# A change to a kernel

A Trainium2 kernel in Tile. Each change is traced through the code before it is run; then its result is given, and at the end why.

## The inputs

From the reference program:

~~~python
kernel_name = 'mk_gnn_resnorm_d2_gnn_r8_920a73'
~~~

The reference program's inputs, by name, type and shape:

~~~text
x: float32 [6250, 160]
src: int32 [200000]
dst: int32 [200000]
edge_attr_10: float32 [200000, 10]
edge_attr_4: float32 [200000, 4]
node_vec1: float32 [6250, 1]
L0_gnn_W1: float32 [64, 64]
L0_gnn_W2: float32 [32, 64]
L0_gnn_W3: float32 [64, 32]
L0_gnn_W4: float32 [32, 32]
L0_gnn_W5: float32 [32, 32]
L0_gnn_Ws: float32 [64, 64]
L0_gnn_Wv: float32 [32, 32]
L1_gnn_W_si0: float32 [64, 64]
L1_gnn_W_si1: float32 [32, 32]
L1_gnn_W_l1_0: float32 [64, 64]
L1_gnn_W_l1_1: float32 [32, 32]
L1_gnn_W_l2_00: float32 [64, 64]
L1_gnn_W_l2_10: float32 [32, 64]
L1_gnn_W_l2_01: float32 [64, 32]
L1_gnn_W_l2_11: float32 [32, 32]
L1_gnn_W_fc1: float32 [10, 100]
L1_gnn_W_fc2: float32 [100, 192]
~~~

## The kernel

This version passes the check below.

~~~python
import math
from contextlib import ExitStack
import concourse.bass as bass
import concourse.tile as tile
from concourse import bass_isa, mybir
from concourse.bass import ds
from concourse.masks import make_identity
from concourse._compat import with_exitstack
F32 = mybir.dt.float32
BF16 = mybir.dt.bfloat16
I32 = mybir.dt.int32
AF = mybir.ActivationFunctionType
ALU = mybir.AluOpType
AX = mybir.AxisListType
PSUM = bass.MemoryType.PSUM
P = 128
N = 6250
E = 200000
D = 160
M0, M1 = 64, 32
J = 4
CH = P * J
NCH = -(-E // CH)
NB = -(-N // P)
EPS = 1e-5
UNROLL = 4
C0 = 1.0 / math.sqrt(M0 + M1)
C1 = math.sqrt(3.0 / (M0 + 2 * M1))
INV3 = 1.0 / math.sqrt(3.0)
INV6 = 1.0 / math.sqrt(6.0)
LIN_S = 1.0 / math.sqrt(M0)
LIN_V = 1.0 / math.sqrt(M1)
FC_SCALE = math.sqrt(2.0) / math.sqrt(10.0) / math.sqrt(100.0)
L2_SCALE = 0.5 / math.sqrt(M0 + M1) / math.sqrt(16.0)
W = 32
NW = N + W + 2
HALF = 312
NWIN = HALF + 2 * (NCH - HALF)
WIDTHS = ((3, 32), (128, 16), (208, 24), (HALF, 32), (NCH, 24))
GRING = 8
PREPARE = 8
def expected(node, sign):
    f = math.sqrt(min(1.0, node / N))
    return (E * f + sign * 5.0 * math.sqrt(E * f * (1.0 - f))) / CH
def opening(b):
    return max(0, math.floor(expected(P * b, -1.0)))
def closing(b):
    return min(NCH - 1, math.ceil(expected(P * (b + 1), 1.0)) - 1)
def interleaved():
    units, groups = HALF // 8, list(range(HALF, NCH, 4))
    order = []
    for u in range(units):
        order += range(8 * u, 8 * u + 8)
        while len(groups) > 3 and (17 - (len(groups) - 3) + 1) * units <= (u + 1) * 18:
            order += range(groups[0], min(groups.pop(0) + 4, NCH))
    for g in groups:
        order += range(g, min(g + 4, NCH))
    return order
ORDER = interleaved()
POS = {c: i for i, c in enumerate(ORDER)}
LATE = next(b for b in range(NB) if opening(b) >= HALF)
def closings():
    last = -3
    at = {}
    for i, b in sorted((max(POS[c] for c in range(opening(b), closing(b) + 1)), b) for b in range(NB)):
        last = at[b] = max(i, last + 3)
    return at
CLOSE = closings()
def floor_of(c):
    done = [b for b in range(NB) if CLOSE[b] < POS[c]]
    near = [b for b in done if (b >= LATE) == (c >= HALF)] or [b for b in done if b < LATE]
    return P * (max(near) + 1) if near else 0
def windows(c):
    return (c,) if c < HALF else (HALF + 2 * (c - HALF), HALF + 2 * (c - HALF) + 1)
def width(c):
    return next(w for end, w in WIDTHS if c < end)
@with_exitstack
def gnn_kernel(ctx: ExitStack, tc: tile.TileContext, x, src, dst, ea, sh, avec,
               w1t, w2t, w3t, w4t, w5t, ws, wv, wsi0, wsi1, wl10, wl11,
               w00, w10, w01, w11, wfc1, wfc2, out):
    nc = tc.nc
    weights = (w1t, w2t, w3t, w4t, w5t, ws, wv, wsi0, wsi1, wl10, wl11, w00, w10, w01, w11, wfc1, wfc2)
    keep = ctx.enter_context(tc.tile_pool(name="keep", bufs=1))
    rel = keep.tile([P, NCH, J], F32, name="rel")
    srcs = keep.tile([P, NCH, J], I32, name="srcs")
    low = keep.tile([1, NWIN + 1], I32, name="low")
    fits = keep.tile([1, 1], I32, name="fits")
    ident = keep.tile([P, P], F32, name="ident")
    iota = keep.tile([P, W], F32, name="iota")
    early = keep.tile([P, 2, J, D], F32, name="early")
    ahead = {}
    with tc.manual_schedule(), tc.tile_pool(name="ends", bufs=1) as ep:
        dsts = ep.tile([P, NCH, J], I32, name="dsts")
        closed = ep.tile([1, NWIN], F32, name="closed")
        wide = ep.tile([1, NWIN], F32, name="wide")
        def fill(row, chunk, end, value):
            if chunk < end:
                nc.vector.memset(row[:, windows(chunk)[0]:windows(end - 1)[-1] + 1], float(value))
        begin = 0
        for c in range(1, NCH + 1):
            if c == NCH or floor_of(c) != floor_of(begin):
                fill(closed, begin, c, floor_of(begin))
                begin = c
        for (end, w), begin in zip(WIDTHS, (0,) + tuple(e for e, _ in WIDTHS)):
            fill(wide, begin, end, w)
        nc.scalar.dma_start(srcs, src)
        nc.sync.dma_start(dsts, dst)
        nc.gpsimd.iota(iota, pattern=[[1, W]], base=0, channel_multiplier=0,
                       allow_small_or_imprecise_dtypes=True)
        make_identity(nc, ident)
        ahead[0] = gathered(nc, early[:, 0], srcs, x, 0)
        nc.vector.tensor_copy(rel, dsts)
        mm = ep.tile([P, 2, NWIN], F32, name="mm")
        halves = [(slice(64 * h, 64 * h + 64), slice(HALF + h, NWIN, 2), slice(HALF, NCH)) for h in range(2)]
        parts = [(slice(0, P), slice(0, HALF), slice(0, HALF))] + halves
        nc.vector.memset(mm[:, :, HALF:NWIN], -2.0 * N)
        for rows, wins, chunks in parts:
            nc.vector.tensor_reduce(mm[rows, 0, wins], rel[rows, chunks, :], AX.X, ALU.max)
            nc.vector.tensor_reduce(mm[rows, 1, wins], rel[rows, chunks, :], AX.X, ALU.min)
            nc.vector.tensor_scalar(mm[rows, 1, wins], mm[rows, 1, wins], -1.0, None, op0=ALU.mult)
        mx = ep.tile([P, 2, NWIN], F32, name="mx")
        nc.gpsimd.partition_all_reduce(mx.rearrange("p a c -> p (a c)"), mm.rearrange("p a c -> p (a c)"),
                                       P, bass_isa.ReduceOp.max)
        ahead[1] = gathered(nc, early[:, 1], srcs, x, 1)
        nc.vector.memset(low, 0)
        lowf = ep.tile([1, NWIN], F32, name="lowf")
        nc.vector.tensor_scalar(lowf, mx[0:1, 1, :], -1.0, 0.0, op0=ALU.mult, op1=ALU.max)
        nc.vector.tensor_scalar(low[:, 0:NWIN], lowf, float(N), None, op0=ALU.min)
        far = ep.tile([1, 5], F32, name="far")
        span = ep.tile([1, NWIN], F32, name="span")
        nc.vector.tensor_add(span, mx[0:1, 0, :], mx[0:1, 1, :])
        nc.vector.tensor_sub(span, span, wide)
        nc.vector.tensor_reduce(far[:, 0:1], span, AX.X, ALU.max)
        for i, row in enumerate((mx[0:1, 0, 0:HALF], mx[0:1, 0, HALF:NWIN], mx[0:1, 1, :])):
            nc.vector.tensor_reduce(far[:, i + 1:i + 2], row, AX.X, ALU.max)
        nc.vector.tensor_add(closed, closed, mx[0:1, 1, :])
        nc.vector.tensor_reduce(far[:, 4:5], closed, AX.X, ALU.max)
        lim = ep.tile([1, 5], F32, name="lim")
        for i, v in enumerate((0, P * LATE, N + 1, 1, 1)):
            nc.vector.memset(lim[:, i:i + 1], float(v))
        nc.vector.tensor_tensor(far, far, lim, op=ALU.is_lt)
        nc.vector.tensor_reduce(fits, far, AX.X, ALU.min)
        for rows, wins, chunks in parts:
            n = chunks.stop - chunks.start
            nc.vector.tensor_tensor(rel[rows, chunks, :], rel[rows, chunks, :],
                                    mx[rows, 1, wins][:, :, None].to_broadcast([rows.stop - rows.start, n, J]),
                                    op=ALU.add)
    go = nc.values_load(fits[0:1, 0:1], min_val=0, max_val=1,
                        skip_runtime_bounds_check_because="a comparison's result")
    with tc.If(go > 0) as both:
        windowed(tc, x, srcs, rel, low, ident, iota, early, ahead, ea, sh, avec, *weights, out)
    with both.Else():
        general(tc, x, srcs, rel, dst, ea, sh, avec, *weights, out)
def gathered(nc, g, srcs, table, c):
    for j in range(J):
        nc.gpsimd.indirect_dma_start(out=g[:, j, :], out_offset=None, in_=table,
                                     in_offset=bass.IndirectOffsetOnAxis(ap=srcs[:, c, j:j + 1], axis=0))
    return g
@with_exitstack
def windowed(ctx: ExitStack, tc: tile.TileContext, x, srcs, rel, low, ident, iota, early, ahead, ea, sh, avec,
             w1t, w2t, w3t, w4t, w5t, ws, wv, wsi0, wsi1, wl10, wl11,
             w00, w10, w01, w11, wfc1, wfc2, out):
    nc = tc.nc
    const = ctx.enter_context(tc.tile_pool(name="const", bufs=1))
    dram = ctx.enter_context(tc.tile_pool(name="dram", bufs=1, space=bass.MemoryType.DRAM))
    ytab = dram.tile([N, D], F32, name="ytab")
    btab = dram.tile([N, D], F32, name="btab")
    acc = const.tile([P, 5, NW], F32, name="acc")
    bank = ctx.enter_context(tc.tile_pool(name="bank", bufs=1, space=PSUM)).tile([P, 512], F32, name="bank")
    ring = const.tile([P, 3, J, 4, W], F32, name="S")
    eps = const.tile([P, 1], F32, name="eps")
    nc.vector.memset(eps, EPS)
    zero = const.tile([P, 5], F32, name="zero")
    nc.vector.memset(zero, 0.0)
    a_sb = const.tile([P, NB], F32, name="a_sb")
    wb = const.tile([P, 5, D], F32, name="wb")
    wn = const.tile([P, 2 * D], F32, name="wn")
    wn2 = const.tile([M1, 2 * D], F32, name="wn2")
    wc = const.tile([P, 5, D], F32, name="wc")
    fc1 = const.tile([P, 100], F32, name="fc1")
    fc2 = const.tile([100, 192], F32, name="fc2")
    def clear(k):
        nc.scalar.activation(acc[:, k, :], zero[:, 0:1].to_broadcast([P, NW]), AF.Copy)
    def prepare(wp, wpp):
        nc.sync.dma_start(a_sb, avec)
        for w in (wb, wn, wn2, wc):
            nc.vector.memset(w, 0.0)
        for r in range(2):
            nc.sync.dma_start(fc1[64 * r:64 * r + 10, :], wfc1)
        nc.sync.dma_start(fc2, wfc2)
        wss = wp.tile([M0, M0], F32, name="wss")
        nc.sync.dma_start(wss, ws)
        wvs = wp.tile([M1, M1], F32, name="wvs")
        nc.sync.dma_start(wvs, wv)
        def product(name, wt, right, scale):
            k, m = wt.shape
            n = right.shape[1]
            ts = wp.tile([k, m], F32, name=name + "_t")
            nc.sync.dma_start(ts, wt)
            pp = wpp.tile([P, D], F32, name="ph")[:m, :n]
            nc.tensor.matmul(pp, ts, right, start=True, stop=True)
            r = wp.tile([m, n], F32, name=name + "_s")
            nc.scalar.activation(r, pp, AF.Copy, scale=scale)
            return r
        p1 = product("p1", w1t, wss, C0 * LIN_S)
        p2 = product("p2", w2t, wss, C0 * INV3 * LIN_S)
        p3 = product("p3", w3t, wvs, C1 * INV3 * LIN_V)
        p4 = product("p4", w4t, wvs, C1 * INV3 * LIN_V)
        p5 = product("p5", w5t, wvs, C1 * INV6 * LIN_V)
        def put(k, block, half, w, vec, sign=1.0):
            g, r = block, k
            cols = slice(0, M0) if vec is None else slice(M0 + M1 * vec, M0 + M1 * (vec + 1))
            nc.vector.tensor_scalar(wb[32 * r:32 * r + 32, g, cols], w[32 * half:32 * half + 32, :],
                                    sign, None, op0=ALU.mult)
        for half in range(2):
            put(0, half, half, p1, None)
            for i in range(3):
                put(i + 1, half, half, p3, i)
        for i in range(3):
            put(0, 2 + i, 0, p4, i)
            put(i + 1, 2 + i, 0, p2, None)
            put((i + 2) % 3 + 1, 2 + (i + 1) % 3, 0, p5, i)
            put((i + 1) % 3 + 1, 2 + (i + 2) % 3, 0, p5, i, -1.0)
        for o, (w_0, w_1) in enumerate(((wl10, wl11), (wsi0, wsi1))):
            nc.sync.dma_start(wn[0:M0, o * D:o * D + M0], w_0)
            for i in range(2):
                nc.sync.dma_start(wn[M0 + M1 * i:M0 + M1 * (i + 1),
                                     o * D + M0 + M1 * i:o * D + M0 + M1 * (i + 1)], w_1)
            nc.sync.dma_start(wn2[:, o * D + 128:o * D + 160], w_1)
        nc.vector.tensor_scalar(wn[0:M0, :], wn[0:M0, :], LIN_S, None, op0=ALU.mult)
        nc.vector.tensor_scalar(wn[M0:P, :], wn[M0:P, :], LIN_V, None, op0=ALU.mult)
        nc.vector.tensor_scalar(wn2, wn2, LIN_V, None, op0=ALU.mult)
        for i in range(3):
            v = slice(M0 + M1 * i, M0 + M1 * (i + 1))
            nc.sync.dma_start(wc[0:32, 2 + i, v], w11)
            for f in range(2):
                nc.sync.dma_start(wc[32 * i + 32:32 * i + 64, f, v], w01[32 * f:32 * f + 32, :])
            nc.sync.dma_start(wc[32 * i + 32:32 * i + 64, 2 + i, 0:M0], w10)
        for f in range(2):
            nc.sync.dma_start(wc[0:32, f, 0:M0], w00[32 * f:32 * f + 32, :])
        nc.vector.tensor_scalar(wc, wc, L2_SCALE, None, op0=ALU.mult)
        for i in range(3):
            w = wc[32 * i + 32:32 * i + 64, 2 + i, 0:M0]
            nc.vector.tensor_scalar(w, w, INV3, None, op0=ALU.mult)
    def sums(layer, table, gp, hp):
        with ExitStack() as s:
            wp = s.enter_context(tc.tile_pool(name=f"w{layer}", bufs=2))
            np_ = s.enter_context(tc.tile_pool(name=f"n{layer}", bufs=2))
            if not layer:
                pn = s.enter_context(tc.tile_pool(name="pn", bufs=1, space=PSUM))
                up = s.enter_context(tc.tile_pool(name="up", bufs=1))
            pa = s.enter_context(tc.tile_pool(name=f"pa{layer}", bufs=3 if layer else 4, space=PSUM))
            if layer:
                xp = s.enter_context(tc.tile_pool(name="xp", bufs=1))
                ph_ = s.enter_context(tc.tile_pool(name="ph", bufs=1, space=PSUM))
                pp = s.enter_context(tc.tile_pool(name="pp", bufs=2, space=PSUM))
            s.enter_context(tc.manual_schedule())
            G, S, SH, ET, H, M, PA, AT, RAW = {}, {}, {}, {}, {}, {}, {}, {}, {}
            def load(c):
                if layer or c not in ahead:
                    G[c] = gathered(nc, gp.tile([P, J, D], F32, name="g"), srcs, table, c)
                else:
                    G[c] = ahead.pop(c)
                if c % 4 == 0 and layer:
                    if POS[c] % 8 >= 4:
                        et = xp.tile([P, 2, CH], F32, name="et")
                    else:
                        et = early.rearrange("p a j d -> p (a j d)")
                        et = et[:, :2 * CH].rearrange("p (s e) -> p s e", s=2)
                    ET[c // 4] = et
                    for i in range(2):
                        if c + 4 <= NCH:
                            nc.sync.dma_start(et[64 * i:64 * i + 10, :, :],
                                              ea[:, c * CH:(c + 4) * CH].rearrange("f (s i e) -> f s i e", s=2, i=2)[:, :, i, :])
                        else:
                            for k in range(c + i, NCH, 2):
                                nc.sync.dma_start(et[64 * i:64 * i + 10, (k - c) // 2, :], ea[:, k * CH:(k + 1) * CH])
                for first, n in GROUPS:
                    if fetched[first] == POS[c]:
                        attributes(first, n)
            GROUPS = sorted(((a, min(32, end - a)) for begin, end in ((0, HALF), (HALF, NCH))
                             for a in range(begin, end, 32)), key=lambda g: POS[g[0]])
            fetched, last = {}, -2
            for first, n in GROUPS:
                fetched[first] = max(0, POS[first] - 8, last + 2)
                last = POS[first]
            def group(c):
                return c - (c - (c >= HALF) * HALF) % 32
            def attributes(first, n):
                raw = RAW[first] = hp.tile([P, 512], F32, name="raw")
                if n < 32:
                    nc.vector.memset(raw, 0.0)
                for q in range(4):
                    nc.sync.dma_start(raw[32 * q:32 * q + n, :],
                                      sh[first:first + n, 32 * q:32 * q + 32, :].rearrange("c p f -> c (p f)"))
            def turn(first):
                sht = SH[first] = hp.tile([P, 16, 32], F32, name="sh1" if first >= HALF else "sh0")
                nc.vector.transpose(sht, RAW.pop(first).rearrange("r (p f) -> r f p", f=16))
            def onehot(c):
                if group(c) == c:
                    turn(c)
                w = width(c)
                oh = bank[:, :J * W].rearrange("p (j n) -> p j n", n=W)
                nc.vector.tensor_tensor(oh[:, :, :w], iota[:, None, :w].to_broadcast([P, J, w]),
                                        rel[:, c, :, None].to_broadcast([P, J, w]), op=ALU.is_equal)
                S[c] = ring[:, POS[c] % 3]
                attr = SH[group(c)][:, :, c - group(c)].rearrange("p (j k) -> p j k", j=J)
                nc.vector.tensor_tensor(S[c][:, :, :, :w], oh[:, :, None, :w].to_broadcast([P, J, 4, w]),
                                        attr[:, :, :, None].to_broadcast([P, J, 4, w]), op=ALU.mult)
            def hidden(c):
                if c % 2 == 0:
                    ph = H["p"] = ph_.tile([100, 2, CH], F32, name="ph")
                    for i in range(min(2, NCH - c)):
                        g = 64 * i
                        nc.tensor.matmul(ph[:, i, :], fc1[g:g + 10, :], ET[c // 4][g:g + 10, c % 4 // 2, :],
                                         start=True, stop=True)
                H[c] = wp.tile([100, J, P], F32, name="h")
                nc.scalar.activation(H[c], H["p"][:, c % 2, :].rearrange("f (p j) -> f j p", j=J),
                                     AF.Relu, scale=FC_SCALE)
            def message(c):
                m = M[c] = wp.tile([P, J, 320], F32, name="m")
                h = H.pop(c)
                for q in range(0, J, 2):
                    pw = pp.tile([P, 2, 192], F32, name="pw")
                    for j in range(2):
                        nc.tensor.matmul(pw[:, j, :], h[:, q + j, :], fc2, start=True, stop=True)
                    y = G[c][:, q:q + 2, :]
                    mq = m[:, q:q + 2, :].rearrange("p j (a u) -> p j a u", a=2)
                    nc.vector.tensor_tensor(
                        mq[:, :, :, 0:64], pw[:, :, 0:128].rearrange("p j (a u) -> p j a u", a=2),
                        y[:, :, None, 0:64].to_broadcast([P, 2, 2, 64]), op=ALU.mult)
                    y1 = y[:, :, 64:160].rearrange("p j (d u) -> p j d u", d=3)
                    for a, w in ((0, 128), (1, 160)):
                        nc.vector.tensor_tensor(
                            mq[:, :, a, 64:160].rearrange("p j (d u) -> p j d u", d=3), y1,
                            pw[:, :, None, w:w + 32].to_broadcast([P, 2, 3, 32]), op=ALU.mult)
            def matmuls(c):
                one = S.pop(c)
                t = M.pop(c) if layer else G[c]
                n = t.shape[2]
                h = P // len(windows(c))
                PA[c] = [pa.tile([P, n + D], F32, name="ab") for w in windows(c)]
                for j in range(J):
                    for i, ab in enumerate(PA[c]):
                        nc.tensor.matmul(ab[:, :n], one[h * i:h * i + h, j, :, :], t[h * i:h * i + h, j, :],
                                         start=(j == 0), stop=(j == J - 1), skip_group_check=True)
                del G[c]
            def add(c):
                for w, ab in zip(windows(c), PA.pop(c)):
                    if w % 8 == 0:
                        n = min(8, NWIN - w)
                        _, AT[w // 8] = nc.values_load_multi_w_load_instructions(
                            low[0:1, w:w + n], engines=[mybir.EngineType.DVE], min_val=0, max_val=N,
                            skip_runtime_bounds_check_because="clamped on chip")
                    n = D * (layer + 1)
                    tr = ab[:, n:].rearrange("p (b f) -> p b f", f=W)
                    blocks = ab[:, :n].rearrange("p (l b f) -> p l b f", b=5, f=32)
                    if layer:
                        nc.vector.transpose(tr, blocks[:, 1])
                        nc.vector.transpose(tr[0:32], blocks[0:32, 0])
                    else:
                        nc.vector.transpose(tr, blocks[:, 0])
                    v = acc[:, :, ds(AT[w // 8][w % 8], width(c))]
                    nc.vector.tensor_tensor(v, v, tr[:, :, :width(c)], op=ALU.add)
            T = {}
            def rows(b):
                return min(P, N - b * P)
            def projected(name, pool, weights, b):
                r = rows(b)
                po = T[name, b] = pool.tile([P, D], F32, name=name)
                for g in range(5):
                    lhs = acc[:, g, b * P:b * P + r]
                    nc.tensor.matmul(po[:r], lhs, weights[:, g, :], start=(g == 0), stop=(g == 4))
            def deviation(b):
                r = rows(b)
                sd = T["sd", b] = np_.tile([P, 1], F32, name="sd")
                nc.scalar.activation(sd[:r], T["mv", b][:r, 1:2], AF.Sqrt, bias=eps[:r])
            def moments(b, z):
                r = rows(b)
                stats = np_.tile([P, 6], F32, name="stats")
                nc.vector.bn_stats(stats[:r], z[:r])
                mv = T["mv", b] = np_.tile([P, 2], F32, name="mv")
                nc.vector.bn_aggr(mv[:r], stats[:r])
            def normed(name, b):
                r = rows(b)
                rs = np_.tile([P, 1], F32, name="rs")
                nc.vector.reciprocal(rs[:r], T.pop(("sd", b))[:r])
                o = T[name, b] = T.pop(("z", b))
                nc.vector.tensor_scalar(o[:r], o[:r], T.pop(("mv", b))[:r, 0:1], rs[:r],
                                        op0=ALU.subtract, op1=ALU.mult)
            def rows_of(name, table, b):
                t = T[name, b] = np_.tile([P, D], F32, name=name)
                nc.sync.dma_start(t[:rows(b)], table[b * P:b * P + rows(b), :])
            def fetch(b):
                rows_of("xt", x, b)
            def project(b):
                projected("ph", pn, wb, b)
            def rectify(b):
                r = rows(b)
                rl = T["rl", b] = np_.tile([P, D], F32, name="rl")
                nc.scalar.activation(rl[:r], T.pop(("ph", b))[:r], AF.Relu)
                nc.scalar.activation(acc[:, :, b * P:b * P + r], zero[:, :, None].to_broadcast([P, 5, r]), AF.Copy)
            def residual(b):
                r = rows(b)
                z = T["z", b] = np_.tile([P, D], F32, name="z")
                nc.vector.scalar_tensor_tensor(z[:r], T.pop(("xt", b))[:r], 2.0, T.pop(("rl", b))[:r],
                                               op0=ALU.mult, op1=ALU.add)
                moments(b, z)
            def turned(b):
                r = rows(b)
                x1 = T["x1", b]
                xp = T["xp", b] = pn.tile([P, 2, P], F32, name="xp")
                nc.tensor.transpose(xp[:, 0, :r], x1[:r, 0:P], ident[:r, :r])
                nc.tensor.transpose(xp[:M1, 1, :r], x1[:r, P:D], ident[:r, :r])
            def kept(b):
                r = rows(b)
                xp = T.pop(("xp", b))
                xT = T["xT", b] = np_.tile([P, 2, P], F32, name="xT")
                nc.scalar.activation(xT[:, 0, :r], xp[:, 0, :r], AF.Copy)
                nc.scalar.activation(xT[:M1, 1, :r], xp[:M1, 1, :r], AF.Copy)
            def linear(b):
                r = rows(b)
                xT = T.pop(("xT", b))
                pl = T["pl", b] = pn.tile([P, 2 * D], F32, name="pl")
                nc.tensor.matmul(pl[:r], xT[:, 0, :r], wn, start=True, stop=False)
                nc.tensor.matmul(pl[:r], xT[:M1, 1, :r], wn2, start=False, stop=True)
            def written(b):
                r = rows(b)
                pl = T.pop(("pl", b))
                y = np_.tile([P, D], F32, name="y")
                nc.scalar.activation(y[:r], pl[:r, 0:D], AF.Copy, scale=a_sb[:r, b:b + 1])
                nc.scalar.dma_start(ytab[b * P:b * P + r, :], y[:r])
                base = np_.tile([P, D], F32, name="base")
                nc.vector.scalar_tensor_tensor(base[:r], pl[:r, D:2 * D], a_sb[:r, b:b + 1], T.pop(("x1", b))[:r],
                                               op0=ALU.mult, op1=ALU.add)
                nc.sync.dma_start(btab[b * P:b * P + r, :], base[:r])
            def fetch_base(b):
                rows_of("base", btab, b)
            def project_last(b):
                r = rows(b)
                po = T["po", b] = bank[:, J * W:J * W + D]
                for g in range(5):
                    lhs = acc[:, g, b * P:b * P + r]
                    nc.tensor.matmul(po[:r], lhs, wc[:, g, :], start=(g == 0), stop=(g == 4))
            def residual_last(b):
                r = rows(b)
                z = T["z", b] = np_.tile([P, D], F32, name="z")
                nc.vector.scalar_tensor_tensor(z[:r], T.pop(("po", b))[:r], a_sb[:r, b:b + 1],
                                               T.pop(("base", b))[:r], op0=ALU.mult, op1=ALU.add)
                moments(b, z)
            def sent(b):
                normed("o", b)
                nc.sync.dma_start(out[b * P:b * P + rows(b), :], T.pop(("o", b))[:rows(b)])
            if layer:
                stages = [(load, 0), (onehot, 1), (hidden, 1), (add, 4), (message, 2), (matmuls, 3)]
                parts = [(fetch_base, 3), (project_last, 5), (residual_last, 6), (deviation, 7), (sent, 8)]
            else:
                stages = [(load, 0), (onehot, 1), (add, 3), (matmuls, 2)]
                parts = [(fetch, 4), (project, 6), (rectify, 7), (residual, 8), (deviation, 9),
                         (lambda b: normed("x1", b), 10), (turned, 11), (kept, 12), (linear, 13), (written, 14)]
            for t in range(max(CLOSE.values()) + 16):
                for f, lag in stages:
                    if 0 <= t - lag < NCH:
                        f(ORDER[t - lag])
                for f, lag in reversed(parts):
                    for b in range(NB):
                        if CLOSE[b] == t - lag:
                            f(b)
                if not layer:
                    for k in range(2 * t, min(2 * t + 2, 5)):
                        clear(k)
                if not layer and t == PREPARE:
                    prepare(up, pn)
    with tc.tile_pool(name="g", bufs=GRING) as gp, tc.tile_pool(name="sh", bufs=1) as hp:
        sums(0, x, gp, hp)
        sums(1, ytab, gp, hp)
@with_exitstack
def general(ctx: ExitStack, tc: tile.TileContext, x, srcs, rel, dst, ea, sh, avec,
            w1t, w2t, w3t, w4t, w5t, ws, wv, wsi0, wsi1, wl10, wl11,
            w00, w10, w01, w11, wfc1, wfc2, out):
    nc = tc.nc
    const = ctx.enter_context(tc.tile_pool(name="any_const", bufs=1))
    dram = ctx.enter_context(tc.tile_pool(name="any_dram", bufs=1, space=bass.MemoryType.DRAM))
    ytab = dram.tile([N, D], F32, name="ytab")
    dsts = rel.bitcast(I32)
    nc.sync.dma_start(dsts, dst)
    a_sb = const.tile([P, NB], F32, name="a_sb")
    nc.sync.dma_start(a_sb, avec)
    ident = const.tile([P, P], F32, name="ident")
    make_identity(nc, ident)
    iota = const.tile([P, P], F32, name="iota")
    nc.gpsimd.iota(iota, pattern=[[1, P]], base=0, channel_multiplier=0,
                   allow_small_or_imprecise_dtypes=True)
    blk = const.tile([P, NB], F32, name="blk")
    nc.gpsimd.iota(blk, pattern=[[P, NB]], base=0, channel_multiplier=0,
                   allow_small_or_imprecise_dtypes=True)
    zl = const.tile([P, P], BF16, name="zl")
    nc.vector.memset(zl, 0.0)
    zr = const.tile([P, 512], BF16, name="zr")
    nc.vector.memset(zr, 0.0)
    eps = const.tile([P, 1], F32, name="eps")
    nc.vector.memset(eps, EPS)
    bnd = const.tile([1, 2, NB], I32, name="bnd")
    with tc.tile_pool(name="any_rng", bufs=1) as rp, tc.tile_pool(name="any_rngp", bufs=1, space=PSUM) as rpp:
        dstf = rp.tile([P, NCH, J], F32, name="dstf")
        nc.vector.tensor_copy(dstf, dsts)
        mm = rp.tile([P, 2, NCH], F32, name="mm")
        nc.vector.tensor_reduce(mm[:, 0, :], dstf, AX.X, ALU.max)
        nc.vector.tensor_reduce(mm[:, 1, :], dstf, AX.X, ALU.min)
        nc.vector.tensor_scalar(mm[:, 1, :], mm[:, 1, :], -1.0, None, op0=ALU.mult)
        mx = rp.tile([P, 2, NCH], F32, name="mx")
        nc.gpsimd.partition_all_reduce(mx.rearrange("p a c -> p (a c)"), mm.rearrange("p a c -> p (a c)"),
                                       P, bass_isa.ReduceOp.max)
        ends = rp.tile([P, 2], F32, name="ends")
        nc.gpsimd.iota(ends[:, 0:1], pattern=[[0, 1]], base=0, channel_multiplier=P,
                       allow_small_or_imprecise_dtypes=True)
        nc.vector.tensor_scalar(ends[:, 1:2], ends[:, 0:1], -1.0, float(-P), op0=ALU.mult, op1=ALU.add)
        cs = rp.tile([P, 2, NCH], F32, name="cs")
        nc.gpsimd.iota(cs[:, 0, :], pattern=[[1, NCH]], base=1, channel_multiplier=0,
                       allow_small_or_imprecise_dtypes=True)
        nc.vector.tensor_scalar(cs[:, 1, :], cs[:, 0, :], -1.0, float(NCH + 1), op0=ALU.mult, op1=ALU.add)
        t = rp.tile([P, NCH], F32, name="t")
        nc.vector.tensor_scalar(t, mx[:, 1, :], ends[:, 1:2], None, op0=ALU.is_gt)
        touch = rp.tile([P, NCH], F32, name="touch")
        nc.vector.scalar_tensor_tensor(touch, mx[:, 0, :], ends[:, 0:1], t, op0=ALU.is_ge, op1=ALU.mult)
        nc.vector.tensor_mul(cs, cs, touch[:, None, :].to_broadcast([P, 2, NCH]))
        far = rp.tile([P, 2], F32, name="far")
        nc.vector.tensor_reduce(far, cs, AX.X, ALU.max)
        st = rp.tile([P, 2], F32, name="st")
        nc.vector.tensor_scalar(st[:, 0:1], far[:, 1:2], -1.0, float(NCH), op0=ALU.mult, op1=ALU.add)
        nc.vector.tensor_sub(st[:, 1:2], far[:, 0:1], st[:, 0:1])
        nc.vector.tensor_scalar(st[:, 1:2], st[:, 1:2], 0.0, None, op0=ALU.max)
        nc.vector.tensor_scalar(st[:, 0:1], st[:, 0:1], float(NCH - 1), None, op0=ALU.min)
        for i in range(2):
            pt = rpp.tile([1, P], F32, name="pt")
            nc.tensor.transpose(pt, st[:, i:i + 1], ident)
            nc.vector.tensor_copy(bnd[:, i, :], pt[:, :NB])
    wb = const.tile([P, 5, D], F32, name="wb")
    nc.vector.memset(wb, 0.0)
    wn = const.tile([P, 2 * D], F32, name="wn")
    nc.vector.memset(wn, 0.0)
    wn2 = const.tile([M1, 2 * D], F32, name="wn2")
    nc.vector.memset(wn2, 0.0)
    wc = const.tile([P, 4, D], F32, name="wc")
    nc.vector.memset(wc, 0.0)
    fc1 = const.tile([10, 100], F32, name="fc1")
    nc.scalar.dma_start(fc1, wfc1)
    fc2 = const.tile([100, 192], F32, name="fc2")
    nc.scalar.dma_start(fc2, wfc2)
    with tc.tile_pool(name="any_wp", bufs=1) as wp, tc.tile_pool(name="any_wpp", bufs=2, space=PSUM) as wpp:
        wss = wp.tile([M0, M0], F32, name="wss")
        nc.sync.dma_start(wss, ws)
        wvs = wp.tile([M1, M1], F32, name="wvs")
        nc.sync.dma_start(wvs, wv)
        def product(name, wt, right, scale):
            k, m = wt.shape
            n = right.shape[1]
            ts = wp.tile([k, m], F32, name=name + "_t")
            nc.sync.dma_start(ts, wt)
            pp = wpp.tile([m, n], F32, name="pp")
            nc.tensor.matmul(pp, ts, right, start=True, stop=True)
            r = wp.tile([m, n], F32, name=name + "_s")
            nc.scalar.activation(r, pp, AF.Copy, scale=scale)
            return r
        p1 = product("p1", w1t, wss, C0 * LIN_S)
        p2 = product("p2", w2t, wss, C0 * INV3 * LIN_S)
        p3 = product("p3", w3t, wvs, C1 * INV3 * LIN_V)
        p4 = product("p4", w4t, wvs, C1 * INV3 * LIN_V)
        p5 = product("p5", w5t, wvs, C1 * INV6 * LIN_V)
        def put(k, block, half, w, vec, sign=1.0):
            g, r = divmod(5 * k + block, 4)
            cols = slice(0, M0) if vec is None else slice(M0 + M1 * vec, M0 + M1 * (vec + 1))
            nc.vector.tensor_scalar(wb[32 * r:32 * r + 32, g, cols], w[32 * half:32 * half + 32, :],
                                    sign, None, op0=ALU.mult)
        for half in range(2):
            put(0, half, half, p1, None)
            for i in range(3):
                put(i + 1, half, half, p3, i)
        for i in range(3):
            put(0, 2 + i, 0, p4, i)
            put(i + 1, 2 + i, 0, p2, None)
            put((i + 2) % 3 + 1, 2 + (i + 1) % 3, 0, p5, i)
            put((i + 1) % 3 + 1, 2 + (i + 2) % 3, 0, p5, i, -1.0)
        for o, (w_0, w_1) in enumerate(((wl10, wl11), (wsi0, wsi1))):
            nc.sync.dma_start(wn[0:M0, o * D:o * D + M0], w_0)
            for i in range(2):
                nc.sync.dma_start(wn[M0 + M1 * i:M0 + M1 * (i + 1),
                                     o * D + M0 + M1 * i:o * D + M0 + M1 * (i + 1)], w_1)
            nc.sync.dma_start(wn2[:, o * D + 128:o * D + 160], w_1)
        nc.vector.tensor_scalar(wn[0:M0, :], wn[0:M0, :], LIN_S, None, op0=ALU.mult)
        nc.vector.tensor_scalar(wn[M0:P, :], wn[M0:P, :], LIN_V, None, op0=ALU.mult)
        nc.vector.tensor_scalar(wn2, wn2, LIN_V, None, op0=ALU.mult)
        def place(block, half, w, vec):
            g, r = divmod(block, 4)
            cols = slice(0, M0) if vec is None else slice(M0 + M1 * vec, M0 + M1 * (vec + 1))
            nc.scalar.dma_start(wc[32 * r:32 * r + 32, g, cols], w[32 * half:32 * half + 32, :])
        for half in range(2):
            place(half, half, w00, None)
            for i, blocks in enumerate(((6, 7), (8, 10), (11, 12))):
                place(blocks[half], half, w01, i)
        for i, block in enumerate((5, 9, 13)):
            place(2 + i, 0, w11, i)
            place(block, 0, w10, None)
        for g in range(4):
            rows = P if g < 3 else M0
            nc.vector.tensor_scalar(wc[:rows, g, :], wc[:rows, g, :], L2_SCALE, None, op0=ALU.mult)
        for block in (5, 9, 13):
            g, r = divmod(block, 4)
            v = wc[32 * r:32 * r + 32, g, :]
            nc.vector.tensor_scalar(v, v, INV3, None, op0=ALU.mult)
    base = const.tile([P, NB, D], F32, name="base")
    def sums(layer, table, acc):
        width = acc.shape[2]
        banks = -(-width // 512)
        with ExitStack() as s:
            pipe_pool = s.enter_context(tc.tile_pool(name=f"any_pipe{layer}", bufs=1))
            work = s.enter_context(tc.tile_pool(name=f"any_work{layer}", bufs=3))
            ps_acc = s.enter_context(tc.tile_pool(name=f"any_psa{layer}", bufs=1, space=PSUM))
            ps_w = s.enter_context(tc.tile_pool(name=f"any_psw{layer}", bufs=2, space=PSUM)) if layer else None
            with tc.For_i(0, NB, 1) as b:
                lo = nc.values_load(bnd[0:1, 0, ds(b, 1)], min_val=0, max_val=NCH - 1,
                                    skip_runtime_bounds_check_because="clamped on chip")
                n = nc.values_load(bnd[0:1, 1, ds(b, 1)], min_val=0, max_val=NCH,
                                   skip_runtime_bounds_check_because="counts chunks")
                ids = work.tile([P, P], F32, name="ids", bufs=1)
                first = work.tile([P, 1], F32, name="first", bufs=1)
                nc.vector.tensor_copy(first, blk[:, ds(b, 1)])
                nc.vector.tensor_scalar(ids, iota, first, None, op0=ALU.add)
                ps = ps_acc.tile([P, banks, 512], F32, name="ps")
                for k in range(banks):
                    nc.tensor.matmul(ps[:, k, :], zl, zr, start=True, stop=False, skip_group_check=True)
                def chunk(i):
                    return nc.s_assert_within(lo + i, 0, NCH - 1,
                                              skip_runtime_bounds_check_because="lo + n is at most NCH")
                def load(pipe, i):
                    c = chunk(i)
                    idx = pipe.intermediate_tile([P, J], I32, name="idx")
                    nc.gpsimd.tensor_copy(idx, srcs[:, ds(c, 1), :].rearrange("p a j -> p (a j)"))
                    g = [pipe.intermediate_tile([P, D], F32, name=f"g{j}") for j in range(J)]
                    for j in range(J):
                        nc.gpsimd.indirect_dma_start(
                            out=g[j], out_offset=None, in_=table,
                            in_offset=bass.IndirectOffsetOnAxis(ap=idx[:, j:j + 1], axis=0))
                    s4 = pipe.intermediate_tile([P, J, 4], F32, name="s4")
                    nc.sync.dma_start(s4.rearrange("p j k -> p (j k)"),
                                      sh[ds(c, 1), :, :].rearrange("c p f -> p (c f)"))
                    r = (idx, s4, *g)
                    if layer:
                        et = pipe.intermediate_tile([10, CH], F32, name="et")
                        nc.sync.dma_start(et, ea[:, ds(c * CH, CH)])
                        r = (et,) + r
                    return r
                def compute(pipe, i, r):
                    c = chunk(i)
                    if layer:
                        et, *r = r
                    idx, s4, *g = r
                    df = work.tile([P, J], F32, name="df")
                    nc.vector.tensor_copy(df, dsts[:, ds(c, 1), :].rearrange("p a j -> p (a j)"))
                    if layer:
                        ph = ps_w.tile([100, CH], F32, name="ph")
                        nc.tensor.matmul(ph, fc1, et, start=True, stop=True)
                        h = work.tile([100, CH], F32, name="h", bufs=2)
                        nc.scalar.activation(h, ph, AF.Relu, scale=FC_SCALE)
                        hv = h.rearrange("f (p j) -> f j p", j=J)
                    for j in range(J):
                        oh = work.tile([P, P], F32, name="oh")
                        nc.vector.tensor_scalar(oh, ids, df[:, j:j + 1], None, op0=ALU.is_equal)
                        os = work.tile([P, 4, P], F32, name="os")
                        nc.vector.tensor_scalar(os[:, 0, :], ids, df[:, j:j + 1], s4[:, j, 0:1],
                                                op0=ALU.is_equal, op1=ALU.mult)
                        for k in range(1, 4):
                            nc.scalar.activation(os[:, k, :], oh, AF.Copy, scale=s4[:, j, k:k + 1])
                        if layer:
                            pw = ps_w.tile([P, 192], F32, name="pw")
                            nc.tensor.matmul(pw, hv[:, j, :], fc2, start=True, stop=True)
                            m = messages(pw, g[j], work)
                            parts = [m[:, 0:160],
                                     m[:, 160:384].rearrange("p (a f) -> p a f", f=32)[:, 0:5:2, :],
                                     m[:, 224:320],
                                     m[:, 160:384].rearrange("p (a f) -> p a f", f=32)[:, 2:7:2, :]]
                            outs = [ps[:, 0, 0:160]] + [ps[:, 0, 160 + 96 * k:256 + 96 * k] for k in range(3)]
                        else:
                            parts = [g[j]] * 4
                            outs = [ps[:, k // 2, (k % 2) * D:(k % 2) * D + D] for k in range(4)]
                        for k in range(4):
                            nc.tensor.matmul(outs[k], os[:, k, :], parts[k], start=False, stop=False,
                                             skip_group_check=True)
                tc.For_i_pipelined([load, compute], 0, n, pool=pipe_pool, unroll=UNROLL)
                if layer:
                    half = width // 2
                    nc.vector.tensor_copy(acc[:, ds(b, 1), :half], ps[:, :, :half])
                    nc.scalar.activation(acc[:, ds(b, 1), half:], ps[:, :, half:width], AF.Copy)
                else:
                    nc.vector.tensor_copy(acc[:, ds(b, 1), 0:320], ps[:, 0:1, 0:320])
                    nc.scalar.activation(acc[:, ds(b, 1), 320:640], ps[:, 1:2, 0:320], AF.Copy)
    def messages(pw, y, work):
        m = work.tile([P, 384], F32, name="m")
        blocks = m[:, 160:384].rearrange("p (a f) -> p a f", f=32)
        y1 = y[:, M0:].rearrange("p (d u) -> p d u", d=3)
        nc.vector.tensor_mul(m[:, 0:64], pw[:, 0:64], y[:, 0:64])
        nc.vector.tensor_mul(m[:, 64:160].rearrange("p (d u) -> p d u", d=3), y1,
                             pw[:, None, 128:160].to_broadcast([P, 3, 32]))
        nc.vector.tensor_mul(blocks[:, 2:5:2, :], pw[:, 64:128].rearrange("p (a f) -> p a f", a=2),
                             y[:, 0:64].rearrange("p (a f) -> p a f", a=2))
        nc.vector.tensor_mul(blocks[:, 0:7:3, :], y1, pw[:, None, 160:192].to_broadcast([P, 3, 32]))
        return m
    def norm(o, z, rows, pool):
        stats = pool.tile([P, 6], F32, name="stats")
        nc.vector.bn_stats(stats[:rows], z)
        mv = pool.tile([P, 2], F32, name="mv")
        nc.vector.bn_aggr(mv[:rows], stats[:rows])
        sd = pool.tile([P, 1], F32, name="sd")
        nc.scalar.activation(sd[:rows], mv[:rows, 1:2], AF.Sqrt, bias=eps[:rows])
        rs = pool.tile([P, 1], F32, name="rs")
        nc.vector.reciprocal(rs[:rows], sd[:rows])
        nc.vector.tensor_scalar(o, z, mv[:rows, 0:1], rs[:rows], op0=ALU.subtract, op1=ALU.mult)
    with tc.tile_pool(name="any_acc0p", bufs=1) as ap0:
        acc = ap0.tile([P, NB, 4 * D], F32, name="acc0")
        sums(0, x, acc)
        with tc.tile_pool(name="any_n0", bufs=3) as np_, tc.tile_pool(name="any_n0t", bufs=1, space=PSUM) as pt, \
                tc.tile_pool(name="any_n0m", bufs=2, space=PSUM) as pm:
            for b in range(NB):
                r = min(P, N - b * P)
                xt = np_.tile([P, D], F32, name="xt")
                nc.sync.dma_start(xt[:r], x[b * P:b * P + r, :])
                tp = pt.tile([P, 5, P], F32, name="tp")
                for g in range(5):
                    nc.tensor.transpose(tp[:, g, :], acc[:, b, g * P:(g + 1) * P], ident)
                at = np_.tile([P, 5, P], F32, name="at")
                nc.vector.tensor_copy(at[:, 0:2, :], tp[:, 0:2, :])
                nc.scalar.activation(at[:, 2:5, :], tp[:, 2:5, :], AF.Copy)
                ph = pm.tile([P, D], F32, name="ph")
                for g in range(5):
                    nc.tensor.matmul(ph, at[:, g, :], wb[:, g, :], start=(g == 0), stop=(g == 4))
                rl = np_.tile([P, D], F32, name="rl")
                nc.scalar.activation(rl, ph, AF.Relu)
                z = np_.tile([P, D], F32, name="z")
                nc.vector.scalar_tensor_tensor(z[:r], xt[:r], 2.0, rl[:r], op0=ALU.mult, op1=ALU.add)
                x1 = np_.tile([P, D], F32, name="x1")
                norm(x1[:r], z[:r], r, np_)
                xp = pt.tile([P, 2, P], F32, name="xp")
                nc.tensor.transpose(xp[:, 0, :r], x1[:r, 0:P], ident[:r, :r])
                nc.tensor.transpose(xp[:M1, 1, :r], x1[:r, P:D], ident[:r, :r])
                xT = np_.tile([P, 2, P], F32, name="xT")
                nc.scalar.activation(xT[:, 0, :r], xp[:, 0, :r], AF.Copy)
                nc.vector.tensor_copy(xT[:M1, 1, :r], xp[:M1, 1, :r])
                pl = pm.tile([P, 2 * D], F32, name="pl")
                nc.tensor.matmul(pl[:r], xT[:, 0, :r], wn, start=True, stop=False)
                nc.tensor.matmul(pl[:r], xT[:M1, 1, :r], wn2, start=False, stop=True)
                y = np_.tile([P, D], F32, name="y")
                nc.scalar.activation(y[:r], pl[:r, 0:D], AF.Copy, scale=a_sb[:r, b:b + 1])
                nc.scalar.dma_start(ytab[b * P:b * P + r, :], y[:r])
                nc.vector.scalar_tensor_tensor(base[:r, b, :], pl[:r, D:2 * D], a_sb[:r, b:b + 1], x1[:r],
                                               op0=ALU.mult, op1=ALU.add)
    with tc.tile_pool(name="any_acc1p", bufs=1) as ap1:
        acc = ap1.tile([P, NB, 448], F32, name="acc1")
        sums(1, ytab, acc)
        with tc.tile_pool(name="any_n1", bufs=3) as np_, tc.tile_pool(name="any_n1t", bufs=2, space=PSUM) as pt, \
                tc.tile_pool(name="any_n1m", bufs=2, space=PSUM) as pm:
            for b in range(NB):
                r = min(P, N - b * P)
                tp = pt.tile([P, 4, P], F32, name="tp")
                at = np_.tile([P, 4, P], F32, name="at")
                for g in range(4):
                    w = min(P, 448 - g * P)
                    nc.tensor.transpose(tp[:w, g, :], acc[:, b, g * P:g * P + w], ident)
                nc.vector.tensor_copy(at[:, 0:2, :], tp[:, 0:2, :])
                nc.scalar.activation(at[:, 2, :], tp[:, 2, :], AF.Copy)
                nc.scalar.activation(at[:M0, 3, :], tp[:M0, 3, :], AF.Copy)
                po = pm.tile([P, D], F32, name="po")
                for g in range(4):
                    w = min(P, 448 - g * P)
                    nc.tensor.matmul(po, at[:w, g, :], wc[:w, g, :], start=(g == 0), stop=(g == 3))
                z = np_.tile([P, D], F32, name="z")
                nc.vector.scalar_tensor_tensor(z[:r], po[:r], a_sb[:r, b:b + 1], base[:r, b, :],
                                               op0=ALU.mult, op1=ALU.add)
                o = np_.tile([P, D], F32, name="o")
                norm(o[:r], z[:r], r, np_)
                nc.sync.dma_start(out[b * P:b * P + r, :], o[:r])
def kernel(**inputs):
    import numpy as np
    import concourse.bacc as bacc
    from concourse.bass_utils import run_bass_kernel_spmd as run
    inp = {k: np.asarray(v) for k, v in inputs.items()}
    ep = NCH * CH
    def by_component(v):
        return np.concatenate([v[:, :M0], v[:, M0:].reshape(N, M1, 3).transpose(0, 2, 1).reshape(N, 3 * M1)], 1)
    def padded(v, rows, value=0):
        return np.concatenate([v, np.full((rows - v.shape[0],) + v.shape[1:], value, v.dtype)], 0)
    def ends(v, value):
        return padded(v, ep, value).reshape(NCH, P, J).transpose(1, 0, 2)
    arrays = {
        "x": by_component(inp["x"]),
        "src": ends(inp["src"], 0),
        "dst": ends(inp["dst"], N),
        "ea": padded(inp["edge_attr_10"], ep).T,
        "sh": padded(inp["edge_attr_4"], ep).reshape(NCH, P, J * 4),
        "avec": padded(inp["node_vec1"], NB * P).reshape(NB, P).T,
    }
    for i in range(1, 6):
        arrays[f"w{i}t"] = inp[f"L0_gnn_W{i}"].T
    for name, key in (("ws", "L0_gnn_Ws"), ("wv", "L0_gnn_Wv"), ("wsi0", "L1_gnn_W_si0"), ("wsi1", "L1_gnn_W_si1"),
                      ("wl10", "L1_gnn_W_l1_0"), ("wl11", "L1_gnn_W_l1_1"), ("w00", "L1_gnn_W_l2_00"),
                      ("w10", "L1_gnn_W_l2_10"), ("w01", "L1_gnn_W_l2_01"), ("w11", "L1_gnn_W_l2_11"),
                      ("wfc1", "L1_gnn_W_fc1"), ("wfc2", "L1_gnn_W_fc2")):
        arrays[name] = inp[key]
    arrays = {k: np.ascontiguousarray(v) for k, v in arrays.items()}
    nc = bacc.Bacc("TRN2", target_bir_lowering=False, num_devices=1)
    args = [nc.dram_tensor(f"in_{k}", v.shape, mybir.dt.from_np(v.dtype), kind="ExternalInput").ap()
            for k, v in arrays.items()]
    args.append(nc.dram_tensor("out_0", (N, D), F32, kind="ExternalOutput").ap())
    with tile.TileContext(nc) as tc:
        gnn_kernel(tc, *args)
    r = run(nc, [{f"in_{k}": v for k, v in arrays.items()}], core_ids=[0])
    got = r.results[0]["out_0"]
    return np.concatenate([got[:, :M0], got[:, M0:].reshape(N, 3, M1).transpose(0, 2, 1).reshape(N, 3 * M1)], 1)
~~~

## The check

Each version is built for the chip and then run in the instruction-level simulator with its race detector on. The run must end, and the outputs must be finite and agree with the reference within bounds. A version can fail by a data race, a semaphore race, a deadlock, NaN or inf, wrong values, a read of memory that it has not written, or a refusal by the build. The simulator fills memory that was never written with NaN and refuses most reads of bytes that still belong to an earlier tile. Tile gives a tile its slot at its first write; tiles of one tag take their slots in the order in which the code first writes them, while other ready work may be reordered; a deadlock over slots is found when the kernel is built.

## Change 1, to the kernel above

~~~diff
--- before.py
+++ after.py
@@ -39,6 +39,7 @@
 WIDTHS = ((3, 32), (128, 16), (208, 24), (HALF, 32), (NCH, 24))
 GRING = 8
 PREPARE = 8
+FINAL = NCH - 25
 def expected(node, sign):
     f = math.sqrt(min(1.0, node / N))
     return (E * f + sign * 5.0 * math.sqrt(E * f * (1.0 - f))) / CH
@@ -63,7 +64,7 @@
     last = -3
     at = {}
     for i, b in sorted((max(POS[c] for c in range(opening(b), closing(b) + 1)), b) for b in range(NB)):
-        last = at[b] = max(i, last + 3)
+        last = at[b] = max(i, last + (2 if i >= NCH - 12 else 3))
     return at
 CLOSE = closings()
 def floor_of(c):
@@ -365,6 +366,11 @@
             T = {}
             def rows(b):
                 return min(P, N - b * P)
+            def sent_rows(engine, b, to, from_):
+                cut = rows(b) // 16 * 16
+                for part in (slice(0, cut), slice(cut, rows(b))):
+                    if part.start < part.stop:
+                        engine.dma_start(to[part], from_[part])
             def projected(name, pool, weights, b):
                 r = rows(b)
                 po = T[name, b] = pool.tile([P, D], F32, name=name)
@@ -429,7 +435,7 @@
                 pl = T.pop(("pl", b))
                 y = np_.tile([P, D], F32, name="y")
                 nc.scalar.activation(y[:r], pl[:r, 0:D], AF.Copy, scale=a_sb[:r, b:b + 1])
-                nc.scalar.dma_start(ytab[b * P:b * P + r, :], y[:r])
+                sent_rows(nc.scalar, b, ytab[b * P:b * P + r, :], y)
                 base = np_.tile([P, D], F32, name="base")
                 nc.vector.scalar_tensor_tensor(base[:r], pl[:r, D:2 * D], a_sb[:r, b:b + 1], T.pop(("x1", b))[:r],
                                                op0=ALU.mult, op1=ALU.add)
@@ -450,21 +456,23 @@
                 moments(b, z)
             def sent(b):
                 normed("o", b)
-                nc.sync.dma_start(out[b * P:b * P + rows(b), :], T.pop(("o", b))[:rows(b)])
+                sent_rows(nc.sync, b, out[b * P:b * P + rows(b), :], T.pop(("o", b)))
             if layer:
                 stages = [(load, 0), (onehot, 1), (hidden, 1), (add, 4), (message, 2), (matmuls, 3)]
-                parts = [(fetch_base, 3), (project_last, 5), (residual_last, 6), (deviation, 7), (sent, 8)]
+                parts = [(fetch_base, 3, 2), (project_last, 5, 4), (residual_last, 6, 5), (deviation, 7, 5),
+                         (sent, 8, 6)]
             else:
                 stages = [(load, 0), (onehot, 1), (add, 3), (matmuls, 2)]
-                parts = [(fetch, 4), (project, 6), (rectify, 7), (residual, 8), (deviation, 9),
-                         (lambda b: normed("x1", b), 10), (turned, 11), (kept, 12), (linear, 13), (written, 14)]
+                parts = [(fetch, 4, 1), (project, 6, 3), (rectify, 7, 4), (residual, 8, 4), (deviation, 9, 4),
+                         (lambda b: normed("x1", b), 10, 5), (turned, 11, 5), (kept, 12, 5), (linear, 13, 6),
+                         (written, 14, 6)]
             for t in range(max(CLOSE.values()) + 16):
                 for f, lag in stages:
                     if 0 <= t - lag < NCH:
                         f(ORDER[t - lag])
-                for f, lag in reversed(parts):
-                    for b in range(NB):
-                        if CLOSE[b] == t - lag:
+                for b in sorted(CLOSE, key=CLOSE.get):
+                    for f, lag, short in parts:
+                        if CLOSE[b] == t - (short if CLOSE[b] >= FINAL else lag):
                             f(b)
                 if not layer:
                     for k in range(2 * t, min(2 * t + 2, 5)):
~~~

### Trace

1. The hunks, in order.
   - `FINAL = NCH - 25`: a new constant.
   - `closings()`: spacing becomes 2 when `i >= NCH - 12`. This alters `CLOSE`, hence `floor_of`, `closed` and the stage times.
   - `sent_rows`: a new helper that cuts a row DMA into a multiple of 16 rows plus a rest.
   - `written`: the `ytab` store goes through it.
   - `sent`: the `out` store goes through it.
   - `parts`: each entry gains a short lag. This touches PSUM tags `ph`, `xp`, `pl` (bufs=1), the region `bank[:, 128:288]`, the `np_` tags (bufs=2) and `acc`.
   - The loop: blocks by ascending `CLOSE` outside, stages in order inside.

2. Constants. `NCH` = ceil(200000/512) = 391, `NB` = 49, `FINAL` = 366, `NCH - 12` = 379. `interleaved()` has 39 units of 8 and 20 groups. Seventeen groups go in between, the k-th after unit count ceil(39k/18). The tail of `ORDER` is: group 376..379 at positions 360..363, unit 296..303 at 364..371, unit 304..311 at 372..379, chunks 380..390 at 380..390.

3. `CLOSE` near the end. With f taken as node/N, the mean chunk of node 128b is 8b, and the margin is 4.367·sqrt(f(1-f)).
   - Block 35, with that f: `closing` 289, position 353.
   - Block 46, with that f: ceil(376.83)-1 = 376, position 360.
   - Block 36, with that f: 297, position 365.
   - Block 37, with that f: 305, position 373.
   - Block 38 (chunks 302..313) and block 39 (310..321), with that f, both contain chunk 311, position 379.
   - Block 47, with that f: 384. Block 48: 390.

   So with that f `CLOSE` is 46:360, 36:365, 37:373, 38:379, 39:381 (formerly 382), 47:384, 48:390. On these closings blocks 37, 38, 39, 47 and 48 take the short lags. On these closings the switch falls in a gap of 8.

4. On these closings, does closing block 39 at 381 lose an edge or break a floor? With that f its highest position is 379, so all its chunks are in. With that f `opening(39)` = 310 and `opening(40)` = floor(318.3) = 318, hence `LATE` = 40. On that `LATE`, `floor_of` of a chunk at position 382 or later is for `c >= HALF`, and late blocks are already done, so `near` holds only late blocks and block 39 does not enter. Chunks below `HALF` end at position 379. The guard `closed` keeps its meaning.

5. Is `acc` complete at the shorter projections? In layer 0 `add` has lag 3 and `project` short lag 3, and `for f, lag in stages` runs before the parts in the same trip. On these closings, at t=376 `add(ORDER[373])` precedes `project(37)`. At t=393 `add(ORDER[390])` precedes `project(48)`. In layer 1 `add` lag 4 meets `project_last` short 4 in the same order. Tile sees the DVE write of `acc` and the later TensorE read, and orders them.

6. Does the earlier clear wipe live sums? `rectify` writes zeros over block b one trip after `project` read it: on these closings, at t=377 for block 37. Every chunk at or before the closing position was added by t=376. Later chunks must have their minimum at or above the floor, which the runtime test on `closed` enforces, and early chunks are held below `P * LATE`. An early window can reach upward into a cleared late block only with zero one-hot columns, which add 0. The clear is harmless.

7. One-slot PSUM tags under `manual_schedule`, layer 0. Would a new tile be written before the old one's last read?
   - On these closings, block 36 (long): project 371, rectify 372, turned 376, kept 377, linear 378, written 379.
   - On these closings, block 37 (short): project 376, rectify 377, turned 378, kept 378, linear 379, written 379.

   For `ph`, on these closings, 372 precedes 376. For `xp`, on these closings, 377 precedes 378. For `pl`, both meet at t=379, where the old tile is read by `written(36)` and the new one written by `linear(37)`. `sorted(CLOSE, key=CLOSE.get)` visits 36 first, so the read is issued first and the slot frees.

8. On these closings, the closest pair, 38 at 379 and 39 at 381: `ph` 382/383 then 384/385, `xp` both stages at 384 then at 386, `pl` 385 then 387. On these closings, block 47: project 387, rectify 388. No overlap at spacing 2.

9. Two-slot `np_` tags. On these closings, `z`, renamed `x1`, lives from residual to written: block 46 368–374, 36 373–379, 37 377–379, 38 383–385, 39 385–387, 47 388–390. At 377, on these closings, only block 36's is still live. At 385, on these closings, block 38's last reads come before block 39's residual or leave one slot free. On these closings, `xt` lives 380–383 for 38, 382–385 for 39 and 385–388 for 47. At 385, on these closings, only 39's is live, and it is read first anyway. `sd`, `mv`, `rs`, `xT` live a trip or so. No third live tile arises.

10. Several stages of a block now share a trip: rectify, residual, deviation, on these closings at 377 for block 37. The inner loop keeps `parts` order, so every `T` entry is set before its pop: `rl` before residual, `mv` before deviation, `xp` before kept, `pl` before written. Old blocks with long lags still run oldest first, the order that `reversed(parts)` produced.

11. Layer 1. `po` sits in `bank` beside the one-hot region. On these closings, project and residual trips are 370/371 (36), 377/378 (37), 383/384 (38), 385/386 (39), 388/389 (47), 394/395 (48). Each read precedes the next write. A bank collision between the TensorE write and `onehot` on VectorE is the Trainium skill's "PSUM bank collisions" hazard. Both accesses are to one tensor `bank`, which Tile serializes by bank, so the moved time changes no protection. A `start=True` clears written bits, not data, so the one-hot values stay. On these closings, `base` lives 381–384, 383–386 and 386–389: at 386 block 39's residual runs before block 47's fetch.

12. `sent_rows`. A full block gives `cut` 128 and an empty second slice, which the `if` skips. Block 48 has 106 rows: slices 0:96 and 96:106. `y[96:106]` was written by `y[:r]`, `o` by `o[:r]`, and the DRAM views have 106 rows. Together they cover the rows once. The Trainium skill's DMA page says issue order between DMAs is not completion order. The two pieces are disjoint, and layer 1's gathers depend on both through the `ytab` tile, as `out` pieces have no later reader.

13. Loop end. `range(max(CLOSE.values()) + 16)` reaches 405. The last layer 0 stage is at 396, and so is the last layer 1 stage, so every block is emitted. `prepare` at t=8 still precedes the first project, leaving its `ph` tiles in order.

14. Weighing. The riskiest new accesses are `pl` at t=379 across the change of lags, closed by the sorted block loop, and `acc` at the short project, closed by stages running before parts with lag equal to `add`. No fault was found, so the forecast is that the run ends with right values.

Verdict before the run: it passes the check (chance of passing: 92 in 100).

### Result

The version deadlocked.

~~~text
DeadlockException: Deadlock detected!
Tile sh0_12443 (needed by I-12444, InstStreamTranspose from kernel.py::299) is waiting for a slot of tag 'sh0' (without tag= or offset=, a tile's tag is its name) of pool 'sh' (bufs=1); all of that tag's slots are held by sh0_10858.
Tile pl_11696 (needed by I-11697, InstMatmult from kernel.py::431) is waiting for a slot of tag 'pl' (without tag= or offset=, a tile's tag is its name) of pool 'pn' (bufs=1); all of that tag's slots are held by pl_11693.
Tile g_11895 (needed by I-11898, InstDMACopy from kernel.py::157) is waiting for a slot of tag 'g' (without tag= or offset=, a tile's tag is its name) of pool 'g' (bufs=8); all of that tag's slots are held by g_11620, g_11671, g_11707, g_11735, g_11763, g_11796, g_11829, g_11860.
If the tiles on a line above must be live at the same time, raise bufs= for their tag or give some of them another tag.
  line 821, in kernel: with tile.TileContext(nc) as tc:
~~~

## Trying a fix

`linear` makes tile `pl` and two matmuls, so `pl_11693`, two matmuls, then `pl_11696` and I-11697 means two calls of `linear` in a row, with no `written` between them. Trips start with a `g` tile, and both numbers lie between `g_11671` and `g_11707`: one trip. A short block runs `written` directly after `linear` (6 and 6), so the first is a long block (13, read at 14) and the second a short one closing 7 trips later. Step 7 has 365 and 373, 8 apart, which does not fit the message; both figures are off. With `bufs=1`, TensorE waits for the reads of the old `pl` on ScalarE and VectorE, and under `tc.manual_schedule()` these stand behind the short block's `written`, which needs the waiting matmuls; `g` and `sh0` likely wait in its wake. The new block-outside loop with mixed lags set it off. With one `pl` slot, emitting each read of `pl` before any other block's `linear` cures it; giving `written` the lag of `linear` does so for every spacing, without more PSUM.

~~~diff
--- before.py
+++ after.py
@@ -466,5 +466,5 @@
                 parts = [(fetch, 4, 1), (project, 6, 3), (rectify, 7, 4), (residual, 8, 4), (deviation, 9, 4),
                          (lambda b: normed("x1", b), 10, 5), (turned, 11, 5), (kept, 12, 5), (linear, 13, 6),
-                         (written, 14, 6)]
+                         (written, 13, 6)]
             for t in range(max(CLOSE.values()) + 16):
                 for f, lag in stages:
~~~

Every block now runs `linear` and `written` back to back, so `pl` has one live tile whatever the closings are. `x1` is released a trip sooner, and no tile lives longer. With closings 7 or 8 apart at the switch, `ph` is free in time, and `xp` is read by the older block first. The remaining risk is that the closings differ from the trace elsewhere and a second one-slot overlap or early projection shows. Chance of passing: 83 in 100.

The patched version passed the check.

The pass confirms that emitting `written` in the trip of `linear` cures the slot fault; the patched version was not run on a chip. It does not settle which closings lie 7 apart. Given up, for every long block, is the trip between the matmuls into `pl` and their readers. The same form remains open at `xp` for a gap of 6, should `CLOSE` ever produce one across `FINAL`.

## Why change 1 failed

A tag with `bufs=1` takes a new tile's first write after the old tile's last use, and under `tc.manual_schedule()` that use must not stand behind the write in a cycle. Before the change one set of lags served all blocks, closings were at least 3 apart, and `reversed(parts)` ran `written` before `linear` in a trip. So each old `pl` was read before the next was written.

On a chip. The build stops while the instructions are being ordered, so no program exists and nothing reaches a chip.

The trace in hindsight. Step 7 went wrong. It closed `pl` with "both meet at t=379", from one hand-computed gap of 8, between 365 and 373. With a gap of 7, both `linear` calls share a trip while the older block's `written` is still ahead.

The trace never derived the unsafe gap from the lags, although 13 - 6 = 7 and 14 - 6 = 8 stand in the printed `parts`. It took its closings as certain.

Step 3's "a gap of 8" and step 14's "closed by the sorted block loop" rest on the same figures, as do the slot counts in step 9. Step 10 checked the order within a block, but not a long-lag block against a short-lag one. The patched version needs no gap for `pl`, so its pass does not confirm the closings.

To carry over. When a change gives later items shorter pipeline lags than earlier ones, and both use a one-buffer tag, derive from the lags every spacing at which the newer item's first write comes before the older item's last read. Treat a spacing one trip from that as open until the schedule constants are evaluated exactly.
